# A change to a kernel

A Trainium2 kernel in Tile for eight cores. Each change is traced through the code before it is run; then its result is given, and at the end why.

## The inputs

From the reference program:

~~~python
kernel_name = 'mk_flamingo_gated_d2_seqx_r8_63ba83'
~~~

The reference program's inputs, by name, type and shape, before any split over the cores:

~~~text
x: bfloat16 [64, 64, 128]
ctx_1024: bfloat16 [64, 64, 128]
g_xattn: bfloat16 [2]
g_ffn: bfloat16 [2]
L0_xattn_Wq: bfloat16 [128, 128]
L0_xattn_bq: bfloat16 [128]
L0_xattn_Wk: bfloat16 [128, 128]
L0_xattn_bk: bfloat16 [128]
L0_xattn_Wv: bfloat16 [128, 128]
L0_xattn_bv: bfloat16 [128]
L0_ffn_centroids: bfloat16 [8, 128]
L0_ffn_ln_g: bfloat16 [8, 128]
L0_ffn_ln_b: bfloat16 [8, 128]
L0_ffn_w1: bfloat16 [8, 512, 128]
L0_ffn_b1: bfloat16 [8, 512]
L0_ffn_w2: bfloat16 [8, 128, 512]
L0_ffn_b2: bfloat16 [8, 128]
L1_xattn_Wq: bfloat16 [128, 128]
L1_xattn_bq: bfloat16 [128]
L1_xattn_Wk: bfloat16 [128, 128]
L1_xattn_bk: bfloat16 [128]
L1_xattn_Wv: bfloat16 [128, 128]
L1_xattn_bv: bfloat16 [128]
L1_ffn_wg_red: bfloat16 [16, 128]
L1_ffn_wg: bfloat16 [8, 16]
L1_ffn_w1: bfloat16 [8, 128, 512]
L1_ffn_b1: bfloat16 [8, 512]
L1_ffn_w2: bfloat16 [8, 512, 128]
L1_ffn_b2: bfloat16 [8, 128]
~~~

## The kernel

This version passes the check below.

~~~python
import math
import concourse.bass as bass
from concourse import mybir
ALL = ("core_a", "core_b", "hbm")
F32 = mybir.dt.float32
F16 = mybir.dt.float16
BF = mybir.dt.bfloat16
I32 = mybir.dt.int32
A = mybir.ActivationFunctionType
OP = mybir.AluOpType
AX = mybir.AxisListType
ET = mybir.EngineType
NT, E, C = 4, 8, 128
NS = E * C
EPS = 1e-5
def input_shard_spec():
    return {
        "x": (ALL, None, None),
        "ctx_1024": (ALL, None, None),
        "L0_ffn_w1": (ALL, None, None),
        "L0_ffn_w2": (ALL, None, None),
        "L0_ffn_ln_g": (ALL, None),
        "L0_ffn_ln_b": (ALL, None),
        "L0_ffn_b1": (ALL, None),
        "L1_ffn_w1": (ALL, None, None),
        "L1_ffn_w2": (ALL, None, None),
        "L1_ffn_b1": (ALL, None),
    }
def kernel(tc, ins, outs):
    nc = tc.nc
    v, s, g, pe = nc.vector, nc.scalar, nc.gpsimd, nc.tensor
    out = outs[0]
    with (
        tc.sbuf_pool(name="c", bufs=1) as cp,
        tc.sbuf_pool(name="w", bufs=3) as wp,
        tc.psum_pool(name="pm", bufs=2) as pm,
        tc.psum_pool(name="ph", bufs=3) as ph,
        tc.psum_pool(name="py", bufs=2) as py,
        tc.psum_pool(name="pacc", bufs=1) as pacc,
    ):
        def ct(shape, dt, name):
            return cp.tile(shape, dt, name=name)
        def bank(name):
            return pm.tile([128, 512], F32, name=name, tag="pm")
        def bank2(name):
            return ph.tile([128, 512], F32, name=name, tag="pp")
        tok = lambda ap: ap.rearrange("b s d -> (b s) d").rearrange("(T p j) d -> p T j d", p=128, j=2)
        xb = ct([128, NT, 128], BF, "xb")
        cb = ct([128, NT, 128], BF, "cb")
        w1n = ct([128, 4, 128], BF, "w1n")
        w2n = ct([128, 512], BF, "w2n")
        wqkv = ct([128, 6, 128], BF, "wqkv")
        cols = ct([128, 8], BF, "cols")
        gt = ct([128, 4], BF, "gt")
        gc = ct([128, 4], F32, "gc")
        Mx = ct([128, 128], BF, "Mx")
        bvb = ct([128, 2, 128], BF, "bvb")
        b1r = ct([1, 2, 512], BF, "b1r")
        cen = ct([8, 128], BF, "cen")
        wgr = ct([16, 128], BF, "wgr")
        wg = ct([8, 16], BF, "wg")
        b2b = ct([128, 2, E, 128], BF, "b2b")
        w1o = ct([128, 512], BF, "w1o")
        mine = ct([128, 2, 1024], BF, "mine")
        ident = ct([128, 128], BF, "ident")
        ones = ct([128, 128], BF, "ones")
        U = ct([128, 128], BF, "U")
        Cm = ct([128, 128], BF, "Cm")
        identh = ct([128, 128], F16, "identh")
        iotah = ct([128, NS], F16, "iotah")
        sli = ct([128, E], I32, "sli")
        slot = ct([128, E], F32, "slot")
        fi = ct([128, E], F32, "fi")
        rev = ct([128, NT, E], F32, "rev")
        ec = ct([128, NT, E], BF, "ec")
        eps1 = ct([128, 1], F32, "eps1")
        eps2 = ct([128, 1], F32, "eps2")
        one = ct([128, 1], F32, "one")
        negm = ct([128, 128], BF, "negm")
        posm = ct([128, 128], BF, "posm")
        lnsc = ct([128, 1], F32, "lnsc")
        glb = ct([128, 2], F32, "glb")
        gcol = ct([128, 1], F32, "gcol")
        tg = ct([128, 4], F32, "tg")
        every = ct([128, 2, E, 1024], BF, "every")
        GT = ct([128, 2, 128], BF, "GT")
        u = ct([128, 2], BF, "u")
        wvT = ct([128, 2, 128], BF, "wvT")
        V = ct([128, 2, 4, 128], BF, "V")
        cT = ct([128, 2, 4, 64], BF, "cT")
        Kt = ct([128, 2, 2, 4, 64], BF, "Kt")
        UC = ct([128, 2, 2, 64], F32, "UC")
        gw = ct([128, 2, 2, E], BF, "gw")
        order = tc.manual_schedule(engines={ET.PE, ET.DVE, ET.Activation, ET.Pool, ET.SP})
        order.__enter__()
        nc.sync.dma_start(out=xb[:].rearrange("p (T j) d -> p T j d", j=2), in_=tok(ins["x"][:, :, :]))
        nc.scalar.dma_start(out=wqkv[:, 0, :], in_=ins["L0_xattn_Wq"][:, :])
        nc.sync.dma_start(out=wqkv[:, 1, :], in_=ins["L0_xattn_Wk"][:, :])
        nc.scalar.dma_start(out=cb[:].rearrange("p (T j) d -> p T j d", j=2), in_=tok(ins["ctx_1024"][:, :, :]))
        s.preload_act_table_set("natural_log_exp_and_others")
        nc.sync.dma_start(out=w1n[:], in_=ins["L0_ffn_w1"][0, :, :].rearrange("(p c) d -> p c d", c=4))
        nc.sync.dma_start(out=w2n[:], in_=ins["L0_ffn_w2"][0, :, :])
        nc.sync.dma_start(out=cols[:, 2:3], in_=ins["L0_ffn_ln_g"][:, :].rearrange("o d -> d o"))
        nc.sync.dma_start(out=wqkv[:, 2, :], in_=ins["L0_xattn_Wv"][:, :])
        nc.sync.dma_start(out=bvb[:, 0, :], in_=ins["L0_xattn_bv"][:].partition_broadcast(128))
        nc.sync.dma_start(out=cen[:], in_=ins["L0_ffn_centroids"][:, :])
        nc.sync.dma_start(out=wg[:], in_=ins["L1_ffn_wg"][:, :])
        nc.sync.dma_start(out=wgr[:], in_=ins["L1_ffn_wg_red"][:, :])
        nc.sync.dma_start(out=b2b[:, 0, :, :], in_=ins["L0_ffn_b2"][:, :].partition_broadcast(128))
        nc.sync.dma_start(out=wqkv[:, 3, :], in_=ins["L1_xattn_Wq"][:, :])
        nc.sync.dma_start(out=wqkv[:, 4, :], in_=ins["L1_xattn_Wk"][:, :])
        nc.sync.dma_start(out=wqkv[:, 5, :], in_=ins["L1_xattn_Wv"][:, :])
        nc.sync.dma_start(out=cols[:, 1:2], in_=ins["L1_xattn_bq"][:].unsqueeze(1))
        nc.sync.dma_start(out=bvb[:, 1, :], in_=ins["L1_xattn_bv"][:].partition_broadcast(128))
        nc.sync.dma_start(out=w1o[:], in_=ins["L1_ffn_w1"][0, :, :])
        nc.sync.dma_start(out=mine[:, 1, 512:1024], in_=ins["L1_ffn_w2"][0, :, :].rearrange("(p c) d -> p (c d)", c=4))
        nc.sync.dma_start(out=b1r[:, 1, :], in_=ins["L1_ffn_b1"][:, :])
        nc.sync.dma_start(out=b2b[:, 1, :, :], in_=ins["L1_ffn_b2"][:, :].partition_broadcast(128))
        v.memset(ones[:], 1.0)
        v.memset(eps1[:], EPS)
        v.memset(eps2[:], EPS * EPS)
        v.memset(one[:], 1.0)
        v.memset(lnsc[:], -0.5 * math.log(128.0))
        v.memset(negm[:], -1.0 / 128)
        v.memset(posm[:], 1.0 / 128)
        g.affine_select(out=ident[:], in_=ones[:], compare_op=OP.is_equal, fill=0.0, base=0, pattern=[[-1, 128]], channel_multiplier=1)
        g.dma_start(out=cols[:, 0:1], in_=ins["L0_xattn_bq"][:].unsqueeze(1))
        g.dma_start(out=cols[:, 3:4], in_=ins["L0_ffn_ln_b"][:, :].rearrange("o d -> d o"))
        g.dma_start(out=b1r[:, 0, :], in_=ins["L0_ffn_b1"][:, :])
        g.dma_start(out=gt[:, 0:2], in_=ins["g_xattn"][:].partition_broadcast(128))
        g.dma_start(out=gt[:, 2:4], in_=ins["g_ffn"][:].partition_broadcast(128))
        g.tensor_scalar(Cm[:], ident[:], -1.0 / 128, None, OP.add)
        g.tensor_tensor(glb[:, 0:1], cols[:, 3:4], cols[:, 2:3], OP.subtract)
        g.tensor_scalar(glb[:, 0:1], glb[:, 0:1], 1.0 / 128, None, OP.mult)
        g.tensor_copy(gcol[:], cols[:, 2:3])
        g.tensor_scalar(Mx[:], ident[:], gcol[:], glb[:, 0:1], OP.mult, OP.add)
        g.tensor_scalar(gc[:], gt[:], 15.0, -15.0, OP.min, OP.max)
        g.affine_select(out=U[:], in_=ones[:], compare_op=OP.is_gt, fill=0.0, base=0, pattern=[[1, 128]], channel_multiplier=-1)
        g.iota(iotah[:], pattern=[[1, NS]], base=0, channel_multiplier=0, allow_small_or_imprecise_dtypes=True)
        def bank3(name):
            return py.tile([128, 512], F32, name=name, tag="py")
        def transposes(src, mk=None):
            pb = (mk or bank)("pm_t")[:].bitcast(BF)[:, 0:len(src) * 128].rearrange("p (a b) -> p a b", b=128)
            for i, a in enumerate(src):
                pe.transpose(pb[:, i, :], a, ident[:])
            return pb
        def halves(ap):
            return ap.rearrange("p (T j) d -> p j T d", j=2)
        def stats(st, mv, x, ts):
            for t in ts:
                v.bn_stats(st[:, t, :], x[:, t, :])
            for t in ts:
                v.bn_aggr(mv[:, t, :], st[:, t, :])
        def rsq(dst, src, mul, eps, bias=0.0):
            s.activation(dst, src, A.Ln, scale=mul, bias=eps)
            s.activation(dst, dst, A.Exp, scale=-0.5, bias=bias)
        def attn_weights_pe(l, mk):
            pg = mk("pm_g")
            pe.matmul(pg[:, 0:128], lhsT=wqkv[:, 3 * l + 1, :], rhs=wqkv[:, 3 * l, :], start=True, stop=True)
            pe.matmul(pg[:, 128:129], lhsT=wqkv[:, 3 * l + 1, :], rhs=cols[:, l:l + 1], start=True, stop=True)
            return pg
        def attn_weights(l, pg):
            gm = ct([128, 1], F32, f"gm{l}")
            v.reduce_sum(gm[:], pg[:, 0:128], axis=AX.X)
            v.tensor_scalar(gm[:], gm[:], -1.0 / 128, None, OP.mult)
            v.tensor_scalar(GT[:, l, :], pg[:, 0:128], gm[:], None, OP.add)
            v.tensor_copy(u[:, l:l + 1], pg[:, 128:129])
        def key_bias(l, mk, scale):
            pu = mk("pm_u")
            for T in range(2):
                for w in range(4):
                    pe.matmul(pu[32 * w:32 * w + 32, T * 64:T * 64 + 64], lhsT=u[:, l:l + 1].to_broadcast([128, 32]), rhs=cT[:, T, w, :], start=True, stop=True)
            s.activation(UC[:, l, :, :].rearrange("p T k -> p (T k)"), pu[:, 0:128], A.Identity, scale=scale)
        def values_t(l, mk):
            return transposes([wqkv[:, 3 * l + 2, :]], mk)
        def values(l, mk):
            pv = mk("pm_v")
            pe.matmul(pv[:].rearrange("p (w d) -> p w d", w=4), lhsT=posm[:], rhs=bvb[:, l, :].unsqueeze(1).to_broadcast([128, 4, 128]), start=True, stop=False, skip_group_check=True)
            for T in range(2):
                for w in range(4):
                    pe.matmul(pv[64 * T:64 * T + 64, w * 128:(w + 1) * 128], lhsT=cT[:, T, w, :], rhs=wvT[:, l, :], start=False, stop=True, skip_group_check=True)
            return pv
        def values_copy(l, pv):
            s.activation(V[:, l, :, :].rearrange("p q d -> p (q d)"), pv[:], A.Identity, scale=tg[:, l:l + 1])
        def scores(l, xT, j, mk):
            S = mk("pm_S")[:, 0:128].rearrange("p (T k) -> p T k", T=2)
            for T in range(2):
                for w in range(4):
                    pe.matmul(S[32 * w:32 * w + 32, T, :], lhsT=xT[:, j, T, 32 * w:32 * w + 32], rhs=Kt[:, l, T, w, :], start=True, stop=True)
            return S
        def nothing():
            pass
        def warm(n):
            heat = pacc.tile([128, 512], F32, name="heat", tag="acc")
            for _ in range(n):
                pe.matmul(heat[:, 0:128], lhsT=ident[:], rhs=ident[:], start=True, stop=True)
        def attend(l, x, S, r, name, fills):
            nm = ct([128, 2, 2], F32, name + "nm")
            Sd = ct([128, 2, 2, 64], F32, name + "Sd")
            Ex = ct([128, 2, 2, 64], BF, name + "E")
            sm = ct([128, 2, 2], F32, name + "sm")
            ETr = ct([128, 2, 128], BF, name + "ET")
            x2 = ct([128, NT, 128], BF, name + "x")
            for j in range(2):
                for T in range(2):
                    t = 2 * T + j
                    v.scalar_tensor_tensor(Sd[:, j, T, :], S[j][:, T, :], r[:, t:t + 1], UC[:, l, T, :], OP.mult, OP.add)
                v.reduce_max(nm[:, j, :], Sd[:, j, :, :], axis=AX.X, negate=True)
            for j in range(2):
                for T in range(2):
                    s.activation(Ex[:, j, T, :], Sd[:, j, T, :], A.Exp, bias=nm[:, j, T:T + 1])
                fills[j]()
                pt = transposes([Ex[:, j, :, :].rearrange("p a b -> p (a b)")])
                fills[2 + j]()
                v.reduce_sum(sm[:, j, :], Ex[:, j, :, :], axis=AX.X)
                if j == 1:
                    v.reciprocal(sm[:], sm[:])
                v.tensor_copy(ETr[:, j, :], pt[:, 0, :])
            warm(2)
            for j in range(2):
                pOs = [(bank3 if j == 0 else bank2)("pO") for _ in range(2)]
                for T in range(2):
                    for w in range(4):
                        pe.matmul(pOs[T][32 * w:32 * w + 32, 0:128],
                                  lhsT=ETr[64 * T:64 * T + 64, j, 32 * w:32 * w + 32],
                                  rhs=V[64 * T:64 * T + 64, l, w, :], start=True, stop=True,
                                  tile_position=(64 * T, 32 * w))
                for T in range(2):
                    t = 2 * T + j
                    v.scalar_tensor_tensor(x2[:, t, :], pOs[T][:, 0:128], sm[:, j, T:T + 1], x[:, t, :], OP.mult, OP.add)
            warm(5)
            return x2
        def turn_half(xT, x_, j, mk):
            pt = transposes([x_[:, 2 * T + j, :] for T in range(2)], mk)
            s.copy(xT[:, j, :, :], pt)
        def share(l):
            with tc.collective(replica_groups=[list(range(8))], shared_outs=[every[:, l, :, :]], sems=1) as cc:
                (recv,) = cc.sems
                cc.remote_dma_broadcast_einops(every[:, l, :, :], mine[:, l, :], remote_sem=recv, repeat="R p f -> S p R f")
                cc.wait_inc(recv, 16, acquire=[every[:, l, :, :]])
        def split_gate(l, pu):
            v.tensor_copy(gw[:, l, 0, :], pu)
            v.tensor_tensor(gw[:, l, 1, :], pu, gw[:, l, 0, :], OP.subtract)
        def logits(l, xT):
            plg = bank("pm_lg")
            warm(3)
            for j in range(2):
                for T in range(2):
                    t = 2 * T + j
                    for i in range(2):
                        pe.matmul(plg[:, t * 8:t * 8 + 8], lhsT=xT[:, j, T, :], rhs=gw[:, l, i, :], start=(i == 0), stop=(i == 1))
            return plg[:, 0:32].rearrange("p (t e) -> p t e", e=8)
        def route(lg, name, after=(nothing, nothing)):
            mx = ct([128, NT], F32, name + "mx")
            v.reduce_max(mx[:], lg, axis=AX.X)
            d = ct([128, NT, E], F32, name + "d")
            v.tensor_tensor(d[:], lg, mx[:].unsqueeze(2).to_broadcast([128, NT, E]), OP.subtract)
            after[0]()
            eq = ct([128, NT, E], F32, name + "eq")
            v.scalar_tensor_tensor(eq[:], d[:], 0.0, rev[:], OP.is_equal, OP.mult)
            m2 = ct([128, NT], F32, name + "m2")
            v.reduce_max(m2[:], eq[:], axis=AX.X)
            after[1]()
            warm(12)
            oh = ct([128, NT, E], BF, name + "oh")
            v.tensor_tensor(oh[:], eq[:], m2[:].unsqueeze(2).to_broadcast([128, NT, E]), OP.is_equal)
            pr = bank("pm_r")
            R = pr[:, 0:32].rearrange("p (t e) -> p t e", e=E)
            pe.matmul(R, lhsT=ones[:], rhs=ec[:], start=True, stop=False, skip_group_check=True)
            pe.matmul(R, lhsT=U[:], rhs=oh[:], start=False, stop=False, skip_group_check=True)
            for t in range(NT - 1):
                pe.matmul(R[:, t + 1:NT, :], lhsT=ones[:], rhs=oh[:, t, :].unsqueeze(1).to_broadcast([128, NT - 1 - t, E]), start=False, stop=(t == 2), skip_group_check=True)
            g1 = ct([128, NT, E], F32, name + "g1")
            v.tensor_tensor(g1[:], R, oh[:], OP.mult)
            pos = ct([128, NT], F32, name + "pos")
            v.reduce_sum(pos[:], g1[:], axis=AX.X)
            return d, mx, oh, pos
        def ffn(l, xh, pos, name, func, fills):
            P = ct([128, NT, NS], BF, name + "P")
            xs = ct([128, NS], BF, name + "xs")
            posh = ct([128, NT], F16, name + "posh")
            prow = ct([128, 512], F16, name + "prow")
            PT = ct([128, E, 512], BF, name + "PT")
            ysb = ct([128, E, 128], BF, name + "y")
            def place(e):
                v.tensor_scalar(PT[:, e, :], prow[:], slot[:, e:e + 1], None, OP.is_equal)
            warm(6)
            v.tensor_copy(posh[:], pos[:])
            pp = bank3("pm_p")
            for t in range(NT):
                pe.matmul(pp[:, t * 128:(t + 1) * 128], lhsT=posh[:, t:t + 1].to_broadcast([128, 128]), rhs=identh[:], start=True, stop=True)
            s.copy(prow[:], pp[:])
            px = [bank2("px") for _ in range(2)]
            for t in range(NT):
                v.tensor_scalar(P[:, t, :], iotah[:], pos[:, t:t + 1], None, OP.is_equal)
                for i in range(2):
                    pe.matmul(px[i][:], lhsT=xh[:, t, :], rhs=P[:, t, i * 512:i * 512 + 512], start=(t == 0), stop=(t == 3))
            fills.get("gather", nothing)()
            for e in range(2):
                place(e)
            for i in range(2):
                s.activation(xs[:, i * 256:i * 256 + 256], px[0][:, i * 256:i * 256 + 256], A.Identity, bias=one[:])
            v.tensor_scalar(xs[:, 512:1024], px[1][:], 1.0, None, OP.add)
            place(2)
            place(3)
            acc = pacc.tile([128, 512], F32, name="acc", tag="acc")
            W = every[:, l, :, :]
            hs, ys = {}, {}
            def hidden(e):
                hp = ph.tile([128, 4, 128], F32, name="pp", tag="pp")
                for c in range(4):
                    pe.matmul(hp[:, c, :], lhsT=W[:, e, c * 128:(c + 1) * 128], rhs=xs[:, e * C:(e + 1) * C], start=True, stop=True)
                hs[e] = wp.tile([128, 4, 128], BF, name="h", tag="h")
                s.activation(hs[e][:], hp[:], func)
            def down(e):
                q = e // 2
                if e % 2 == 0:
                    ys[q] = bank3("y")
                for c in range(4):
                    pe.matmul(ys[q][:, (e % 2) * 128:(e % 2) * 128 + 128], lhsT=hs[e][:, c, :], rhs=W[:, e, 512 + c * 128:512 + (c + 1) * 128], start=(c == 0), stop=(c == 3))
                if e % 2 == 1:
                    v.tensor_tensor(ysb[:, 2 * q:2 * q + 2, :], ys[q][:, 0:256].rearrange("p (a d) -> p a d", a=2), b2b[:, l, 2 * q:2 * q + 2, :], OP.add)
            def scatter(q):
                for t in (0, 2, 1, 3):
                    for e in (2 * q, 2 * q + 1):
                        pe.matmul(acc[:, t * 128:(t + 1) * 128], lhsT=PT[:, e, t * 128:(t + 1) * 128], rhs=ysb[:, e, :], start=(e == 0 and t == 0), stop=(e == 7), skip_group_check=True)
            hidden(0)
            hidden(1)
            hidden(2)
            for e in range(E):
                if e < 4:
                    place(4 + e)
                down(e)
                if e + 3 < E:
                    hidden(e + 3)
                fills.get(e, nothing)()
                if e in (3, 5):
                    scatter(e // 2 - 1)
            scatter(2)
            fills.get("last", nothing)()
            scatter(3)
            return acc
        def normalised(x, mv, r, name):
            nb = ct([128, NT], F32, name + "nb")
            xh = ct([128, NT, 128], BF, name + "xh")
            def go():
                v.scalar_tensor_tensor(nb[:], mv[:, :, 0], -1.0, r[:], OP.mult, OP.mult)
                for t in range(NT):
                    s.activation(xh[:, t, :], x[:, t, :], A.Identity, scale=r[:, t:t + 1], bias=nb[:, t:t + 1])
            return xh, go
        st = ct([128, NT, 6], F32, "st")
        mv0 = ct([128, NT, 2], F32, "mv0")
        for t in range(NT):
            v.bn_stats(st[:, t, :], xb[:, t, :])
        x0T = ct([128, 2, 2, 128], BF, "x0T")
        turn_half(x0T, xb, 0, bank)
        turn_half(x0T, xb, 1, bank)
        pg = attn_weights_pe(0, bank2)
        attn_weights(0, pg)
        for t in range(NT):
            v.bn_aggr(mv0[:, t, :], st[:, t, :])
        pts = [transposes([cb[:, 2 * T + j, :] for j in range(2)], mk) for T, mk in ((0, bank3), (1, bank2))]
        for T in range(2):
            (s.copy if T else v.tensor_copy)(cT[:, T, :, :].rearrange("p w (j i) -> p j w i", j=2), pts[T].rearrange("p j (w i) -> p j w i", w=4))
        r0 = ct([128, NT], F32, "r0")
        rsq(r0[:], mv0[:, :, 1], 1.0, eps1[:], lnsc[:])
        pt1 = transposes([w1n[:, c, :] for c in range(4)], bank)
        for T, mk in ((0, bank3), (1, bank2)):
            pk = mk("pm_k")
            pe.matmul(pk[:, 0:256], lhsT=GT[:, 0, :], rhs=cT[:, T, :, :].rearrange("p w k -> p (w k)"), start=True, stop=True)
            (s.copy if T else v.tensor_copy)(Kt[:, 0, T, :, :].rearrange("p w k -> p (w k)"), pk[:, 0:256])
        key_bias(0, bank2, 128 ** -0.5)
        ptv = values_t(0, bank2)
        S = [scores(0, x0T, j, mk) for j, mk in ((0, bank3), (1, bank))]
        s.copy(wvT[:, 0, :], ptv[:, 0, :])
        w1raw = ct([128, 512], BF, "w1raw")
        w2v = w2n[:].rearrange("p (f c) -> p c f", c=4)
        cenT = ct([128, 8], BF, "cenT")
        s.copy(w1raw[:], pt1.rearrange("p c f -> p (c f)"))
        pv = values(0, bank2)
        pt2 = transposes([w2v[:, c, :] for c in range(4)], bank2)
        pc1 = bank3("pm_c")
        pe.transpose(pc1[:].bitcast(BF)[:, 0:8], cen[:], ident[0:8, 0:8])
        L = {}
        def fill00():
            s.activation(tg[:], gc[:], A.Exp, scale=2.0)
            s.activation(tg[:], tg[:], A.Ln, bias=one[:])
            s.activation(tg[:], tg[:], A.Exp, scale=-1.0)
            s.activation(tg[:], tg[:], A.Identity, scale=-2.0, bias=one[:])
            values_copy(0, pv)
        def fill02():
            v.tensor_copy(cenT[:], pc1[:].bitcast(BF)[:, 0:8])
            pd = bank3("pm_d")
            pe.matmul(pd[:], lhsT=Mx[:], rhs=w1raw[:], start=True, stop=False)
            pe.matmul(pd[:].rearrange("p (c f) -> p c f", c=4), lhsT=posm[0:1, :], rhs=b1r[:, 0, :].rearrange("o (f c) -> o c f", c=4), start=False, stop=True)
            L["pd"] = pd
        def fill01():
            s.copy(mine[:, 0, 512:1024].rearrange("p (c f) -> p c f", c=4), pt2)
            s.copy(mine[:, 0, 0:512], L["pd"][:])
        def fill03():
            pc2 = bank("pm_c")
            pe.matmul(pc2[:, 0:8], lhsT=Cm[:], rhs=cenT[:], start=True, stop=True)
            split_gate(0, pc2[:, 0:8])
        x1 = x1b = attend(0, xb, S, r0, "a0", (fill00, fill01, fill02, fill03))
        g.iota(sli[:], pattern=[[C, E]], base=0, channel_multiplier=1)
        g.tensor_copy(slot[:], sli[:])
        g.tensor_copy(fi[:], iotah[:, 0:E])
        g.tensor_scalar(rev[:], fi[:].unsqueeze(1).to_broadcast([128, NT, E]), -1.0, 8.0, OP.mult, OP.add)
        g.tensor_copy(ec[:], fi[:].unsqueeze(1).to_broadcast([128, NT, E]))
        g.tensor_copy(identh[:], ident[:])
        wgf = ct([8, 16], F32, "wgf")
        sq = ct([8, 16], F32, "sq")
        nrm = ct([8, 1], F32, "nrm")
        wgu = ct([8, 16], BF, "wgu")
        wguT = ct([16, 8], BF, "wguT")
        gu = ct([128, 2, 8], BF, "gu")
        g.tensor_copy(wgf[:], wg[:])
        g.tensor_tensor(sq[:], wgf[:], wgf[:], OP.mult)
        share(0)
        x1T = ct([128, 2, 2, 128], BF, "x1T")
        turn_half(x1T, x1b, 0, bank)
        turn_half(x1T, x1b, 1, bank)
        mv = ct([128, NT, 2], F32, "f0mv")
        stats(st, mv, x1, (0, 2, 1, 3))
        r1 = ct([128, NT], F32, "f0r1")
        r2 = ct([128, NT], F32, "f0r2")
        lg = logits(0, x1T)
        rsq(r2[:], mv[:, :, 1], 1.0 + EPS, eps2[:])
        xh, norm = normalised(x1, mv, r2, "f0")
        def wg_norm():
            v.reduce_sum(nrm[:], sq[:], axis=AX.X)
        d, mx, oh, pos = route(lg, "f0", (norm, wg_norm))
        rsq(r1[:], mv[:, :, 1], 1.0, eps1[:])
        al = ct([128, NT], F32, "al")
        r1g = ct([128, NT], F32, "r1g")
        base = ct([128, NT, 128], F32, "base")
        mvf0 = mv
        def gather_fill():
            L["pd"] = bank("pm_d")
            pe.matmul(L["pd"][:], lhsT=negm[:], rhs=w1o[:], start=True, stop=False)
            pe.matmul(L["pd"][:], lhsT=posm[0:1, :], rhs=b1r[:, 1, :], start=False, stop=True)
            L["pg"] = attn_weights_pe(1, bank)
            v.tensor_scalar(r1g[:], r1[:], tg[:, 2:3], None, OP.mult)
            v.tensor_tensor(al[:], mx[:], r1[:], OP.mult)
            for t in range(NT):
                g.tensor_scalar(base[:, t, :], x1[:, t, :], mvf0[:, t, 0:1], r1g[:, t:t + 1], OP.subtract, OP.mult)
            g.tensor_tensor(base[:], base[:], x1[:], OP.add)
            s.activation(al[:], al[:], A.Exp, scale=-1.0)
            v.tensor_scalar(nrm[:], nrm[:], 1e-8, None, OP.max)
            s.activation(nrm[:], nrm[:], A.Ln)
            s.activation(nrm[:], nrm[:], A.Exp, scale=-0.5)
        def f0():
            v.tensor_scalar(wgu[:], wgf[:], nrm[:], None, OP.mult)
            v.tensor_scalar(al[:], al[:], 1.0, None, OP.add)
        def f1():
            pd1 = L["pd"]
            v.tensor_tensor(mine[:, 1, 0:512].rearrange("p (c f) -> p c f", c=4), w1o[:].rearrange("p (f c) -> p c f", c=4), pd1[:].rearrange("p (f c) -> p c f", c=4), OP.add)
        def f3():
            attn_weights(1, L["pg"])
            L["pc"] = bank("pm_c")
            pe.transpose(L["pc"][:].bitcast(BF)[0:16, 0:8], wgu[:], ident[0:8, 0:8])
            v.tensor_copy(wguT[:], L["pc"][:].bitcast(BF)[0:16, 0:8])
        def f5():
            L["pu"] = bank("pm_c")
            pe.matmul(L["pu"][:, 0:8], lhsT=wgr[:], rhs=wguT[:], start=True, stop=True)
            v.tensor_copy(gu[:, 0, :], L["pu"][:, 0:8])
            v.tensor_tensor(gu[:, 1, :], L["pu"][:, 0:8], gu[:, 0, :], OP.subtract)
            v.reciprocal(al[:], al[:])
            v.tensor_scalar(al[:], al[:], tg[:, 2:3], None, OP.mult)
        def last():
            pk = bank("pm_k")
            pe.matmul(pk[:], lhsT=GT[:, 1, :], rhs=cT[:].rearrange("p T w k -> p (T w k)"), start=True, stop=True)
            s.copy(Kt[:, 1, :, :, :].rearrange("p T w k -> p (T w k)"), pk[:])
            key_bias(1, bank2, 1.0)
            ptv = values_t(1, bank2)
            s.copy(wvT[:, 1, :], ptv[:, 0, :])
        acc = ffn(0, xh, pos, "f0", A.Relu, {"gather": gather_fill, 0: f0, 1: f1, 3: f3, 5: f5, "last": last})
        pu = bank("pm_c")
        for i in range(2):
            pe.matmul(pu[:, 0:8], lhsT=Cm[:], rhs=gu[:, i, :], start=(i == 0), stop=(i == 1))
        split_gate(1, pu[:, 0:8])
        share(1)
        pv1 = values(1, bank2)
        x2 = ct([128, NT, 128], BF, "x2")
        x2b = x2
        x2T = ct([128, 2, 2, 128], BF, "x2T")
        mv = ct([128, NT, 2], F32, "a1mv")
        ra = ct([128, NT], F32, "a1r")
        tj = lambda ap, j: ap.rearrange("p (T j) -> p j T", j=2)[:, j, :]
        S = []
        for j in range(2):
            for T in range(2):
                t = 2 * T + j
                v.scalar_tensor_tensor(x2[:, t, :], acc[:, t * 128:(t + 1) * 128], al[:, t:t + 1], base[:, t, :], OP.mult, OP.add)
            if j == 0:
                values_copy(1, pv1)
            stats(st, mv, x2, (j, 2 + j))
            turn_half(x2T, x2b, j, bank)
            rsq(tj(ra[:], j), tj(mv[:, :, 1], j), 1.0, eps1[:])
            S.append(scores(1, x2T, j, bank2))
        x3 = x3b = attend(1, x2, S, ra, "a1", (nothing, nothing, lambda: warm(4), nothing))
        x3T = ct([128, 2, 2, 128], BF, "x3T")
        turn_half(x3T, x3b, 0, bank)
        turn_half(x3T, x3b, 1, bank)
        mv = ct([128, NT, 2], F32, "f1mv")
        stats(st, mv, x3, (0, 2, 1, 3))
        r1 = ct([128, NT], F32, "f1r1")
        rsq(r1[:], mv[:, :, 1], 1.0, eps1[:])
        lg = logits(1, x3T)
        xh, norm = normalised(x3, mv, r1, "f1")
        d, mx, oh, pos = route(lg, "f1", (norm, nothing))
        sc = ct([128, NT], F32, "sc")
        ex = ct([128, NT, E], F32, "ex")
        g.tensor_tensor(ex[:], d[:], r1[:].unsqueeze(2).to_broadcast([128, NT, E]), OP.mult)
        s.activation(ex[:], ex[:], A.Exp)
        s.preload_act_table_set("gelu_and_others")
        def f0():
            v.reduce_sum(sc[:], ex[:], axis=AX.X)
        def f1():
            v.reciprocal(sc[:], sc[:])
            v.tensor_scalar(sc[:], sc[:], tg[:, 3:4], None, OP.mult)
        acc = ffn(1, xh, pos, "f1", A.Gelu, {0: f0, 1: f1})
        xo = ct([128, NT, 128], BF, "xo")
        allx = ct([128, 2, 8, 256], BF, "allx")
        ov = out[:, :, :].rearrange("b s d -> (b s) d").rearrange("(r T p j) d -> p T r j d", p=128, T=2, j=2)
        for t in range(NT):
            v.scalar_tensor_tensor(xo[:, t, :], acc[:, t * 128:(t + 1) * 128], sc[:, t:t + 1], x3[:, t, :], OP.mult, OP.add)
        with tc.collective(replica_groups=[list(range(8))], shared_outs=[allx[:]], sems=2) as cc:
            for T in range(2):
                cc.remote_dma_broadcast_einops(allx[:, T, :, :], xo[:, 2 * T:2 * T + 2, :].rearrange("p j d -> p (j d)"), remote_sem=cc.sems[T], repeat="R p f -> S p R f")
            for T in range(2):
                cc.wait_inc(cc.sems[T], 16, acquire=[allx[:, T, :, :]])
        for T in range(2):
            for r in range(0, 8, 4):
                (nc.sync if r == 0 else nc.scalar).dma_start(out=ov[:, T, r:r + 4, :, :], in_=allx[:, T, r:r + 4, :].rearrange("p r (j d) -> p r j d", j=2))
        order.__exit__(None, None, None)
~~~

## The check

Each version is built for the chip and then run in the instruction-level simulator with its race detector on. The run must end, and the outputs must be finite and agree with the reference within bounds. A version can fail by a data race, a semaphore race, a deadlock, NaN or inf, wrong values, a read of memory that it has not written, or a refusal by the build. The simulator fills memory that was never written with NaN and refuses most reads of bytes that still belong to an earlier tile. Tile gives a tile its slot at its first write; tiles of one tag take their slots in the order in which the code first writes them, while other ready work may be reordered; a deadlock over slots is found when the kernel is built.

## Change 1, to the kernel above

~~~diff
--- before.py
+++ after.py
@@ -275,13 +275,11 @@
             pos = ct([128, NT], F32, name + "pos")
             v.reduce_sum(pos[:], g1[:], axis=AX.X)
             return d, mx, oh, pos
-        def ffn(l, xh, pos, name, func, fills):
-            P = ct([128, NT, NS], BF, name + "P")
-            xs = ct([128, NS], BF, name + "xs")
-            posh = ct([128, NT], F16, name + "posh")
-            prow = ct([128, 512], F16, name + "prow")
-            PT = ct([128, E, 512], BF, name + "PT")
-            ysb = ct([128, E, 128], BF, name + "y")
+        work = [[ct(shape, dt, f"f{l}{n}") for n, shape, dt in (
+            ("P", [128, NT, NS], BF), ("xs", [128, NS], BF), ("posh", [128, NT], F16), ("prow", [128, 512], F16),
+            ("PT", [128, E, 512], BF), ("ysb", [128, E, 128], BF))] for l in range(2)]
+        def ffn(l, xh, pos, func, fills, acc=None, first=True, final=True):
+            P, xs, posh, prow, PT, ysb = work[l]
             def place(e):
                 v.tensor_scalar(PT[:, e, :], prow[:], slot[:, e:e + 1], None, OP.is_equal)
             warm(6)
@@ -303,7 +301,8 @@
             v.tensor_scalar(xs[:, 512:1024], px[1][:], 1.0, None, OP.add)
             place(2)
             place(3)
-            acc = pacc.tile([128, 512], F32, name="acc", tag="acc")
+            if acc is None:
+                acc = pacc.tile([128, 512], F32, name="acc", tag="acc")
             W = every[:, l, :, :]
             hs, ys = {}, {}
             def hidden(e):
@@ -323,7 +322,7 @@
             def scatter(q):
                 for t in (0, 2, 1, 3):
                     for e in (2 * q, 2 * q + 1):
-                        pe.matmul(acc[:, t * 128:(t + 1) * 128], lhsT=PT[:, e, t * 128:(t + 1) * 128], rhs=ysb[:, e, :], start=(e == 0 and t == 0), stop=(e == 7), skip_group_check=True)
+                        pe.matmul(acc[:, t * 128:(t + 1) * 128], lhsT=PT[:, e, t * 128:(t + 1) * 128], rhs=ysb[:, e, :], start=(first and e == 0 and t == 0), stop=(final and e == 7), skip_group_check=True)
             hidden(0)
             hidden(1)
             hidden(2)
@@ -430,6 +429,14 @@
         def wg_norm():
             v.reduce_sum(nrm[:], sq[:], axis=AX.X)
         d, mx, oh, pos = route(lg, "f0", (norm, wg_norm))
+        most = ct([1, 2], F32, "most")
+        flag = ct([1, 1], I32, "flag")
+        def count(l, oh):
+            pn = bank("pm_n")
+            for t in range(NT):
+                pe.matmul(pn[0:1, 0:8], lhsT=ones[:, 0:1], rhs=oh[:, t, :], start=(t == 0), stop=(t == 3))
+            v.reduce_max(most[:, l:l + 1], pn[0:1, 0:8], axis=AX.X)
+        keep0 = (x1, xh, pos, oh)
         rsq(r1[:], mv[:, :, 1], 1.0, eps1[:])
         al = ct([128, NT], F32, "al")
         r1g = ct([128, NT], F32, "r1g")
@@ -450,6 +457,7 @@
             s.activation(nrm[:], nrm[:], A.Ln)
             s.activation(nrm[:], nrm[:], A.Exp, scale=-0.5)
         def f0():
+            count(0, keep0[3])
             v.tensor_scalar(wgu[:], wgf[:], nrm[:], None, OP.mult)
             v.tensor_scalar(al[:], al[:], 1.0, None, OP.add)
         def f1():
@@ -474,7 +482,7 @@
             key_bias(1, bank2, 1.0)
             ptv = values_t(1, bank2)
             s.copy(wvT[:, 1, :], ptv[:, 0, :])
-        acc = ffn(0, xh, pos, "f0", A.Relu, {"gather": gather_fill, 0: f0, 1: f1, 3: f3, 5: f5, "last": last})
+        acc = ffn(0, xh, pos, A.Relu, {"gather": gather_fill, 0: f0, 1: f1, 3: f3, 5: f5, "last": last})
         pu = bank("pm_c")
         for i in range(2):
             pe.matmul(pu[:, 0:8], lhsT=Cm[:], rhs=gu[:, i, :], start=(i == 0), stop=(i == 1))
@@ -516,15 +524,62 @@
         s.preload_act_table_set("gelu_and_others")
         def f0():
             v.reduce_sum(sc[:], ex[:], axis=AX.X)
+            count(1, oh)
+            v.tensor_scalar(flag[:], most[:, 0:1], most[:, 1:2], float(C), OP.max, OP.is_gt)
         def f1():
             v.reciprocal(sc[:], sc[:])
             v.tensor_scalar(sc[:], sc[:], tg[:, 3:4], None, OP.mult)
-        acc = ffn(1, xh, pos, "f1", A.Gelu, {0: f0, 1: f1})
+        acc = ffn(1, xh, pos, A.Gelu, {0: f0, 1: f1})
+        full = nc.values_load(flag[0:1, 0:1], min_val=0, max_val=1, skip_runtime_bounds_check_because="result of a comparison")
         xo = ct([128, NT, 128], BF, "xo")
         allx = ct([128, 2, 8, 256], BF, "allx")
         ov = out[:, :, :].rearrange("b s d -> (b s) d").rearrange("(r T p j) d -> p T r j d", p=128, T=2, j=2)
         for t in range(NT):
             v.scalar_tensor_tensor(xo[:, t, :], acc[:, t * 128:(t + 1) * 128], sc[:, t:t + 1], x3[:, t, :], OP.mult, OP.add)
+        def rounds(l, xh, pos, oh, func, name):
+            oe = ct([128, NT, E], F32, name + "oe")
+            rank = ct([128, NT], F32, name + "rank")
+            ok = ct([128, NT], F32, name + "ok")
+            pr = ct([128, NT], F32, name + "pr")
+            v.tensor_tensor(oe[:], oh[:], ec[:], OP.mult)
+            v.reduce_sum(rank[:], oe[:], axis=AX.X)
+            v.scalar_tensor_tensor(rank[:], rank[:], float(-C), pos[:], OP.mult, OP.add)
+            acc = pacc.tile([128, 512], F32, name="acc", tag="acc")
+            for k in range(4):
+                v.tensor_scalar(ok[:], rank[:], float(C * k), None, OP.is_ge)
+                v.scalar_tensor_tensor(ok[:], rank[:], float(C * k + C), ok[:], OP.is_lt, OP.mult)
+                v.tensor_scalar(pr[:], pos[:], float(1 - C * k), None, OP.add)
+                v.tensor_tensor(pr[:], pr[:], ok[:], OP.mult)
+                v.tensor_scalar(pr[:], pr[:], -1.0, None, OP.add)
+                ffn(l, xh, pr, func, {}, acc, k == 0, k == 3)
+            return acc
+        order.__exit__(None, None, None)
+        with tc.If(full > 0):
+            x1, xh, pos, oh = keep0
+            acc = rounds(0, xh, pos, oh, A.Relu, "s0")
+            for t in range(NT):
+                v.scalar_tensor_tensor(x2[:, t, :], acc[:, t * 128:(t + 1) * 128], al[:, t:t + 1], base[:, t, :], OP.mult, OP.add)
+            stats(st, mv, x2, range(NT))
+            rsq(ra[:], mv[:, :, 1], 1.0, eps1[:])
+            for j in range(2):
+                turn_half(x2T, x2, j, bank)
+            S = [scores(1, x2T, j, mk) for j, mk in ((0, bank), (1, bank3))]
+            x3s = attend(1, x2, S, ra, "s1", (nothing,) * 4)
+            for j in range(2):
+                turn_half(x3T, x3s, j, bank)
+            stats(st, mv, x3s, range(NT))
+            rsq(r1[:], mv[:, :, 1], 1.0, eps1[:])
+            lg = logits(1, x3T)
+            xh, norm = normalised(x3s, mv, r1, "s2")
+            d, mx, oh, pos = route(lg, "s2", (norm, nothing))
+            v.tensor_tensor(ex[:], d[:], r1[:].unsqueeze(2).to_broadcast([128, NT, E]), OP.mult)
+            s.activation(ex[:], ex[:], A.Exp)
+            v.reduce_sum(sc[:], ex[:], axis=AX.X)
+            v.reciprocal(sc[:], sc[:])
+            v.tensor_scalar(sc[:], sc[:], tg[:, 3:4], None, OP.mult)
+            acc = rounds(1, xh, pos, oh, A.Gelu, "s2")
+            for t in range(NT):
+                v.scalar_tensor_tensor(xo[:, t, :], acc[:, t * 128:(t + 1) * 128], sc[:, t:t + 1], x3s[:, t, :], OP.mult, OP.add)
         with tc.collective(replica_groups=[list(range(8))], shared_outs=[allx[:]], sems=2) as cc:
             for T in range(2):
                 cc.remote_dma_broadcast_einops(allx[:, T, :, :], xo[:, 2 * T:2 * T + 2, :].rearrange("p j d -> p (j d)"), remote_sem=cc.sems[T], repeat="R p f -> S p R f")
@@ -533,4 +588,3 @@
         for T in range(2):
             for r in range(0, 8, 4):
                 (nc.sync if r == 0 else nc.scalar).dma_start(out=ov[:, T, r:r + 4, :, :], in_=allx[:, T, r:r + 4, :].rearrange("p r (j d) -> p r j d", j=2))
-        order.__exit__(None, None, None)
~~~

### Trace

1. The diff, hunk by hunk.
 - `ffn` loses its local tiles. `work` holds two sets of P, xs, posh, prow, PT and ysb (pool `c`), and `ffn` takes `acc`, `first` and `final`.
 - `acc` (tag "acc", one slot) is made only if none is passed.
 - `scatter` has start and stop gated by `first` and `final`.
 - After `route(lg, "f0", ...)`: `most` [1,2], `flag` [1,1] I32, and `count`, which takes a `bank("pm_n")` (tag "pm", two slots) and issues four PE matmuls and one DVE `reduce_max`. `keep0` holds references.
 - Layer 0's `f0` begins with `count(0, keep0[3])`, and the `ffn` call loses its name argument.
 - Layer 1's `f0` gains `count(1, oh)` and the flag. `values_load` follows the second `ffn`.
 - `rounds`, then `order.__exit__` moved ahead of `tc.If(full > 0)`, whose body recomputes from layer 0's FFN. The old exit at the end goes.

2. `work`: are names, shapes or space wrong? Per layer and partition: P 4*1024*2 = 8192, xs 2048, posh 8, prow 1024, PT 8*512*2 = 8192, ysb 2048 bytes. These equal the removed tiles, and only "y" became "ysb". Names f0P to f1ysb collide with no f0mx, f0d, f0nb or f0mv. The new If-path tiles are mainly s1x, s1ET, s1E, s1Sd and s2xh, about 1 KiB or less each. Growth is small.

3. `scatter` on the normal path: `first=True, final=True` gives `start=(e == 0 and t == 0)` and `stop=(e == 7)`, as before. In `rounds`, k=0 starts once, k=1 and k=2 neither start nor stop, and k=3 stops. The has_written bits stay set across rounds, so sums accumulate as long as no other matmul with start touches that bank.

4. `count` as operands: `pn[0:1, 0:8]` has lhsT `ones[:, 0:1]` (K=128, M=1) and rhs `oh[:, t, :]` of 8 columns, both BF. Four trips, start at t=0 and stop at t=3, give the per-expert counts. `reduce_max` reads one PSUM operand and writes `most[0:1, l]`. Legal, and `oh` was written in `route` before.

5. Which slots of tag "pm" are held when layer 0's `count` runs? `ffn(0)` calls `fills.get("gather")` before any `down`. In `gather_fill`, `L["pd"] = bank("pm_d")` is written by two PE matmuls, taking one slot, and `L["pg"] = attn_weights_pe(1, bank)` is written by two more, taking the other. Earlier holders are finished: plg is last read by the subtraction for `d`, and pm_r by `g1`, both in `route`. So both slots hold pd and pg.

6. Who reads these last? pd: `f1`, `v.tensor_tensor(mine[:, 1, 0:512]..., pd1[:]..., OP.add)`, called at e=1. pg: `attn_weights(1, L["pg"])` in `f3`, called at e=3. Before the change, the next "pm" tile was `L["pc"]` in `f3`, after both readers; two slots were exactly enough.

7. Now e=0: `place(4)`, `down(0)`, `hidden(3)`, `f0`. `count` opens pn, the third "pm" tile. Its first PE matmul needs pd's or pg's slot to be free. pd becomes free only after the DVE add in `f1`, and pg only after the DVE reads in `f3`.

8. Can the DVE reach `f1`'s add first? `order = tc.manual_schedule(engines={ET.PE, ET.DVE, ...})` is entered at the top and still open here, and names both PE and DVE. Written DVE order after `down(0)`: `reduce_max(most[:, 0:1], pn...)`, two tensor_scalars, then at e=1 `place(5)`, the `ysb` add, then `f1`'s add. The Trainium skill's PSUM page gives the VectorE queue as strict FIFO. So the `reduce_max` stands ahead of the release of pd, and it waits for pn's matmuls.

9. The cycle: PE pn matmul → slot of pd → DVE `f1` add → DVE `reduce_max` ahead of it → PE pn matmul. PE also holds the matmuls of `down(1)` behind pn, and the `ysb` add at e=1 waits for these, which blocks the same way. Could the scheduler lift the `f1` add earlier, since its inputs pd and w1o are ready? Only if the written order were not kept for DVE; the listed engines under manual scheduling say it is. The implementation of `manual_schedule` is not printed.

10. Layer 1's `count(1, oh)`: no gather fill there, so plg and pm_r have been read. pn finds a free slot. `most[:, 0:1]` and `most[:, 1:2]` are [1,1] operands on partition 0, `flag` is written before `values_load`. No cycle in this one.

11. `rounds` and tag "acc": for k=0, `warm(6)` writes heat, then `scatter` first writes `acc`. For k=1, `warm(6)` asks for a new heat in the single slot while `acc` still has rounds 1 to 3 and the DVE read to come. In written order this too would be a wait on itself. But `order.__exit__` stands before the If, so heat matmuls, which nothing reads, may be postponed until `acc` is released. This place is open to reordering and is weaker than step 9.

12. The selection arithmetic: rank = pos − C*e from `oe`; ok is rank in [Ck, Ck+C); pr = (pos + 1 − Ck)*ok − 1 gives pos − Ck or −1. −1 matches no iota entry or slot. Consistent. `xo` is written before the If and perhaps rewritten inside, ahead of the collective.

13. Weighing: the third live "pm" tile at e=0 of layer 0 sits on the unconditional path and closes a cycle in the fixed PE and DVE orders, independent of timing. The heat tile in `rounds` is second, of the same kind and avoidable by reordering. The expectation is that the build finds a deadlock over the "pm" slots.

Verdict before the run: it deadlocks (chance of passing: 6 in 100).

### Result

The version deadlocked.

~~~text
concourse.bass_interp.DeadlockException: Deadlock detected!
Tile pm_n_578 (needed by I-579, InstMatmult from kernel.py::437) is waiting for a slot of tag 'pm' of pool 'pm' (bufs=2); all of that tag's slots are held by pm_d_519, pm_g_522.
If the tiles on a line above must be live at the same time, raise bufs= for their tag or give some of them another tag.
Core 0, ins I-580, InstMatmult from kernel.py::437 deadlocked waiting for instruction I-579, InstMatmult from kernel.py::437 to start in instruction I-580
Core 0, ins I-581, InstMatmult from kernel.py::437 deadlocked waiting for instruction I-580, InstMatmult from kernel.py::437 to start in instruction I-581
Core 0, ins I-583, InstTensorReduce from kernel.py::438 deadlocked waiting for instruction I-582, InstMatmult from kernel.py::437 to complete in instruction I-583
Core 0, ins I-584, InstTensorScalarPtr from kernel.py::461 deadlocked waiting for instruction I-583, InstTensorReduce from kernel.py::438 to start in instruction I-584
Core 0, ins I-585, InstTensorScalarPtr from kernel.py::462 deadlocked waiting for instruction I-584, InstTensorScalarPtr from kernel.py::461 to start in instruction I-585
Core 0, ins I-586, InstTensorScalarPtr from kernel.py::284 deadlocked waiting for instruction I-585, InstTensorScalarPtr from kernel.py::462 to start in instruction I-586
Core 0, ins I-587, InstMatmult from kernel.py::319 deadlocked waiting for instruction I-582, InstMatmult from kernel.py::437 to start in instruction I-587
Core 0, ins I-588, InstMatmult from kernel.py::319 deadlocked waiting for instruction I-587, InstMatmult from kernel.py::319 to start in instruction I-588
Core 0, ins I-589, InstMatmult from kernel.py::319 deadlocked waiting for instruction I-588, InstMatmu
~~~

## Trying a fix

Step 9 found this cycle: `pm_n_578` needs a "pm" slot for I-579 while `pm_d_519` and `pm_g_522` hold both. The count must follow the readers in `f3`; the end of `f5` does. The `warm(6)` of `rounds`, which step 11 leaves in doubt on tag "acc", is guarded too.

~~~diff
--- before.py
+++ after.py
@@ -283,5 +283,6 @@
             def place(e):
                 v.tensor_scalar(PT[:, e, :], prow[:], slot[:, e:e + 1], None, OP.is_equal)
-            warm(6)
+            if acc is None:
+                warm(6)
             v.tensor_copy(posh[:], pos[:])
             pp = bank3("pm_p")
@@ -458,5 +459,4 @@
             s.activation(nrm[:], nrm[:], A.Exp, scale=-0.5)
         def f0():
-            count(0, keep0[3])
             v.tensor_scalar(wgu[:], wgf[:], nrm[:], None, OP.mult)
             v.tensor_scalar(al[:], al[:], 1.0, None, OP.add)
@@ -476,4 +476,5 @@
             v.reciprocal(al[:], al[:])
             v.tensor_scalar(al[:], al[:], tg[:, 2:3], None, OP.mult)
+            count(0, keep0[3])
         def last():
             pk = bank("pm_k")
~~~

At the end of `f5` the only earlier "pm" holders are the two `pm_c` tiles, whose DVE reads are written before the count, and `pm_k` in `last` finds a slot in turn. In `rounds`, no heat tile now falls between the first and last write of `acc`. No space is added. The remaining risk lies in what the deadlock hid: the register load, the `If` body outside the manual order and its activation tables. Chance of passing: 77 in 100.

The patched version passed the check.

The run confirms that the move and the guard together pass; the guard on `warm(6)` is not proven necessary, and the patched version was not run on a chip. It cures the fault for the check; `rounds` gives up its warming matmuls. "must follow the readers in `f3`" is too strong: `pd` is read in `f1`, and the end of `f1` would free a slot.

## Why change 1 failed

A tile gets a slot of its tag only after the last reader of the slot's earlier tile. Under `tc.manual_schedule` PE and DVE keep their written order, so that reader must not stand behind an instruction that waits for the new tile, be it the new tile's own reader or work queued behind its matmuls on PE. The rule comes from code and message together. Before the change `f3` opened the next "pm" tile after both readers, which kept two slots enough.

On a chip. The build stops while the instructions are being ordered, so no program exists and nothing reaches a chip.

The trace in hindsight. The forecast of a deadlock was right. Steps 5 to 9 decided it and hold. Step 8 rested partly on the unprinted `manual_schedule`; the start-to-start waits in the message bear out the kept order. Step 11's doubt about `heat` against `acc` is not settled by these runs: the failing build stops at the "pm" tag, and the patched version opens no `heat` between the rounds.

To carry over. When a change inserts a helper that opens a PSUM tile into a manually ordered kernel, list the tag's tiles still unread at that point. If they fill `bufs`, check that the last reader of one of them can run without waiting for the helper, be it through an engine's written order, through its data or through a slot that it needs. A reader that the helper does not hold up in any way, be it through an engine's written order, through its data or through a slot that it needs, is safe wherever it is written.
